# A change to a kernel

A Trainium2 kernel in raw Bass. Each change is traced through the code before it is run; then its result is given, and at the end why.

## The inputs

The reference program's inputs, by name, type and shape:

~~~text
x: float32 [16, 256, 256]
ctx_1024: float32 [16, 77, 256]
L0_attn_w_qkv: float32 [768, 256]
L0_attn_w_out: float32 [256, 256]
L0_attn_b_out: float32 [256]
L0_xattn_Wq: float32 [256, 256]
L0_xattn_bq: float32 [256]
L0_xattn_Wk: float32 [256, 256]
L0_xattn_bk: float32 [256]
L0_xattn_Wv: float32 [256, 256]
L0_xattn_bv: float32 [256]
L0_ffn_ln1_weight: float32 [256]
L0_ffn_ln1_bias: float32 [256]
L0_ffn_ln2_weight: float32 [256]
L0_ffn_ln2_bias: float32 [256]
L0_ffn_qkv_weight: float32 [384, 256]
L0_ffn_proj_weight: float32 [256, 256]
L0_ffn_router_weight: float32 [8, 256]
L0_ffn_moe_w1: float32 [8, 256, 512]
L0_ffn_moe_w2: float32 [8, 512, 256]
~~~

## The kernel

This version passes the check below. Parts that the changes do not touch are left out, as marked.

~~~python
from contextlib import ExitStack
import numpy as np
import concourse.bass as bass
from concourse import mybir
F32 = mybir.dt.float32
F32R = mybir.dt.float32r
BF16 = mybir.dt.bfloat16
I32 = mybir.dt.int32
U32 = mybir.dt.uint32
ALU = mybir.AluOpType
ACT = mybir.ActivationFunctionType
AX = mybir.AxisListType.X
P = 128
B, N, D = 16, 256, 256
TOKENS = B * N
C = D // P
T = N // P
HD = 16
CTX = 77
H, KV = 16, 4
REP = H // KV
NI = 4
SENDS = 3
GROUPS = TOKENS // P // NI
TILES = TOKENS // P
E, F = 8, 512
K4 = F // P
SEGMENT = TOKENS + P
ROW = D + 5
MOE_TILES = 2 * TOKENS // P + E - 1
REGION_START, REGION_KB = 143328, 84
EPS = 1e-5
LOW = -1e38
BIG = 3.4028234663852886e38
class Steps:
    def __init__(self, eng, sem):
        self.eng, self.sem, self.base, self.n = eng, sem, 0, 0
    def mark(self, ins):
        ins.then_inc(self.sem, 1)
        self.n += 1
        return self.base + self.n
    def need(self, value):
        self.eng.wait_ge(self.sem, value)
    def need_apart(self, value):
        wait_apart(self.eng, self.sem, value)
    def chain(self, ins):
        self.need(self.mark(ins))
    def repeat(self, count, per):
        entry = self.base + self.n
        with self.eng.Fori(0, count) as j:
            self.base, self.n = j * per + entry, 0
            yield j
            assert self.n == per, f"{self.n} steps a turn"
        self.base, self.n = entry + count * per, 0
def wait(eng, sem, value):
    if not isinstance(value, int) or value > 0:
        eng.wait_ge(sem, value)
def wait_apart(eng, sem, value):
    eng.wait_ge(sem, value)
    eng.nop(nofuse=True)
def bcast(ap, shape):
    return ap.to_broadcast(shape)
class Batch:
    def __init__(self, turn, par):
        self.turn, self.par, self.n = turn, par, turn * 2 + par
    def off(self, d):
        return Batch(self.turn + (self.par + d) // 2, (self.par + d) % 2)
    @property
    def there(self):
        return not isinstance(self.n, int) or 0 <= self.n < B
def upto(n):
    return min(n, B) if isinstance(n, int) else n
class Memory:
    def __init__(self, nc, stack, prefix):
        self.nc, self.stack, self.prefix = nc, stack, prefix
    def sb(self, name, shape, dt=F32):
        return self.stack.enter_context(self.nc.sbuf_tensor(f"{self.prefix}_{name}", shape, dt))
    def ps(self, name, shape):
        return self.stack.enter_context(self.nc.psum_tensor(f"{self.prefix}_{name}", shape, F32))
    def sem(self, name):
        return self.stack.enter_context(self.nc.semaphore(f"{self.prefix}_{name}"))
# ... lines 82 to 87 left out
def layer_norm_stats(steps, nc, rows, stats, mv, to_pool):
    k = rows.shape[1]
    for t in range(k):
        last = steps.mark(nc.vector.bn_stats(stats[:, t, :], rows[:, t, :]))
# ... lines 92 to 97 left out
def context_keys(nc, mem_all, dram, const, kept):
    KEYS = B * CTX
# ... lines 100 to 103 left out
    with ExitStack() as stack:
# ... lines 105 to 112 left out
        wk_in, wq_in, biases_in = m.sem("wk_in"), m.sem("wq_in"), m.sem("biases_in")
        ctx_in = [m.sem(f"ctx_in{i}") for i in range(PIECES)]
        bq_cols, piece_mm = m.sem("bq_cols"), m.sem("piece_mm")
        weights_high, weights_split = m.sem("weights_high"), m.sem("weights_split")
        act_read, dve_read = m.sem("act_read"), m.sem("dve_read")
        w_parts = {SPLIT_AFTER + 2 * c: ("w_qkv", slice(c, c + 1)) for c in range(C)} | {SPLIT_AFTER + 2 * C: ("w_out", slice(0, C))}
        part_in = [m.sem(f"part_in{i}") for i in range(C + 1)]
# ... lines 120 to 122 left out
        def wait_read(eng, n):
            eng.wait_ge(dve_read if n % 2 else act_read, n // 2 + 1)
        with nc.Block() as block:
            @block.sync
            def _(sp):
                sp.dma_start(w_k[:, :, :], dram["xw_k"]).then_inc(wk_in, 16)
                for ch in range(PIECES):
                    cols = slice(ch * CH, (ch + 1) * CH)
# ... lines 131 to 139 left out
            def _(act):
# ... lines 141 to 145 left out
                for n in range(0, len(pieces), 2):
                    kind, o, ch = pieces[n]
                    cols = slice(ch * CH, (ch + 1) * CH)
# ... lines 149 to 161 left out
            def _(dve):
                dve.wait_ge(biases_in, 32)
                nc.vector.tensor_copy(b_q_cols[:, :, :], bcast(b_q[:, :].unsqueeze(2), [P, C, P])).then_inc(bq_cols, 1)
                for n in range(1, len(pieces), 2):
                    kind, o, ch = pieces[n]
                    cols = slice(ch * CH, (ch + 1) * CH)
# ... lines 168 to 181 left out
            def _(pe):
                pe.wait_ge(wk_in, 16)
                for n, (kind, o, ch) in enumerate(pieces):
                    cols = slice(ch * CH, (ch + 1) * CH)
# ... lines 186 to 203 left out
def two_attentions(nc, mem_all, dram, const, kept, keep):
    with ExitStack() as stack:
        m = Memory(nc, stack, "at")
# ... lines 207 to 209 left out
        resid, x2_out = keep["resid"], keep["x2_out"]
# ... lines 211 to 234 left out
        prob_t = m.sb("prob_t", [CTX, T, P])
        x2 = [m.sb(f"x2_{i}", [P, T, D + 1]) for i in range(2)]
        s = [m.sb(f"s{i}", [P, T, D]) for i in range(2)]
        stats = [m.sb(f"stats{i}", [P, T, 6]) for i in range(2)]
        mv = [m.sb(f"mv{i}", [P, T, 2]) for i in range(2)]
        var = [m.sb(f"var{i}", [P, T]) for i in range(2)]
        scaled_mean, shift = m.sb("scaled_mean", [P, T]), m.sb("shift", [P, T])
        own_var = m.sb("own_var", [P, T])
        rstd = [m.sb(f"rstd{i}", [P, T]) for i in range(2)]
        p_sum = p_x1 = m.ps("p_sum_x1", [P, C, N])
        p_q = p_s = m.ps("p_q_s", [P, C, N])
        p_kv = [m.ps(f"p_kv{t}", [P, 2 * D]) for t in range(T)]
        p_num = [m.ps("p_num_v", [P, 2 * D]), m.ps("p_num_p", [P, 2 * D])]
        p_v, p_p = p_num
        p_out = p_att = m.ps("p_out_att", [P, 2, D])
        p_o = m.ps("p_o", [P, T, D])
        x_t_in = kept["x_t_in"]
        x_tok_in, ctx_in = ([m.sem(f"{n}{i}") for i in range(2)] for n in ("x_tok_in", "ctx_in"))
        s_ready, var_ready, var_done, rstd_ready = (
            [m.sem(f"{n}{i}") for i in range(2)] for n in ("s_ready", "var_ready", "var_done", "rstd_ready"))
        (ones_set, q_mm, kv_mm, sum_mm, num_mm, out_mm, q_exp, kv_act, att_mm, q_ready, k_ready, diag_ready, att_ready, att_high, att_split, x_high,
         x_split,
         bias_added, x1_ready, x1_bv_ready, x1_t_mm, s_mm, p_t_mm, v_mm, o_mm, x1_t_ready, sc_ready, exp_done,
         prob_t_ready, xv_ready, x2_ready, mean_scaled, shift_ready, own_var_step, x2_scale_ready, dve_step) = (m.sem(n) for n in (
# ... lines 259 to 264 stand in the diff
            for j in repeat(B // 2 - 3):
                step(Batch(j + 2, 0))
                step(Batch(j + 2, 1))
            for b in range(B - 2, B + 3):
                step(Batch(b // 2, b % 2))
        def plain_repeat(eng):
            def repeat(count):
                with eng.Fori(0, count) as j:
                    yield j
            return repeat
        with nc.Block() as block:
            @block.sync
            def _(sp):
                def load_x_t(k):
                    wait(sp, x_split, k.n - 1)
                    sp.dma_start(x_t[k.par][:, :, :], dram["x_t"][:, :, bass.ds(k.n * N, N)]).then_inc(x_t_in[k.par], 16)
                def load_later_weights():
                    for name in ("ln1_w", "ln1_b", "ln2_w", "ln2_b"):
                        sp.dma_start(keep[name][:, :], dram[name]).then_inc(keep["weights_in"], 16)
                    for name in ("w_qkv2", "w_router"):
                        sp.dma_start(keep[name][:, :, :], dram[name]).then_inc(keep["weights_in"], 16)
                    for half in range(2):
                        sp.dma_start(keep["w_proj"][half * P // 2:(half + 1) * P // 2, :, :], dram["w_proj"])\
                          .then_inc(keep["weights_in"], 16)
                def load_experts(k):
                    sp.dma_start(keep["w1"][:, k.n:k.n + 1, :], dram["moe_w1_rows"][:, k.n:k.n + 1, :])\
                      .then_inc(keep["experts_in"], 16)
                    sp.dma_start(keep["w2"][:, 2 * k.n:2 * k.n + 2, :], dram["moe_w2_rows"][:, 2 * k.n:2 * k.n + 2, :])\
                      .then_inc(keep["experts_in"], 16)
                def load_rows(k):
                    if k.off(2).there:
                        load_x_t(k.off(2))
                    wait(sp, s_ready[0], k.n - 1)
                    sp.dma_start(x_tok[k.par][:, :, :], dram["x_rows"][:, bass.ds(k.n * T, T), :])\
                      .then_inc(x_tok_in[k.par], 16)
                def load_context(k):
                    wait(sp, v_mm, k.n - 1)
                    sp.dma_start(ctx_b[k.par][:, :, :], dram["ctx_t"][:, :, bass.ds(k.n * CTX, CTX)])\
                      .then_inc(ctx_in[k.par], 16)
                    load_experts(k)
# ... lines 305 to 313 stand in the diff
                load_later_weights()
                for n in range(2, B + 4):
                    if n < B:
                        load_rows(Batch(n // 2, n % 2))
                    if n >= 4:
                        place_rows(Batch((n - 4) // 2, n % 2))
                    if n < B:
                        load_context(Batch(n // 2, n % 2))
            @block.gpsimd
            def _(pool):
                for i in range(2):
                    ins = nc.gpsimd.memset(v[i][:, :, :, P:P + 1], 1.0)
                ins.then_inc(ones_set, 1)
                pool.wait_ge(weights_in, 48)
                def root(which, turns):
                    wait_apart(pool, var_ready[which], turns)
                    nc.gpsimd.tensor_scalar(var[which][:, :], mv[which][:, :, 1], EPS, None, ALU.add).then_inc(var_done[which], 1)
                    pool.wait_ge(var_done[which], turns)
                    nc.gpsimd.tensor_tensor(rstd[which][:, :], var[which][:, :], const["minus_half"][:, 0:T], ALU.pow)\
                      .then_inc(rstd_ready[which], 1)
                def x_low(k):
                    pool.wait_ge(x_high, k.n + 1)
                    nc.gpsimd.tensor_tensor(x_lo[k.par][:, :, :], x_t[k.par][:, :, :], x_hi[k.par][:, :, :].bitcast(F32),
                                            ALU.subtract).then_inc(x_split, 1)
                def step(k):
# ... lines 339 to 351 left out
                    if old.there:
# ... lines 353 to 364 left out
                        wait(pool, x2_out[old.par], old.turn * T * 16)
                        nc.gpsimd.tensor_tensor(x2[old.par][:, :, D], own_var[:, :], const["minus_half"][:, 0:T], ALU.pow)\
                          .then_inc(x2_scale_ready, 1)
                x_low(Batch(0, 0))
                pipeline(step, plain_repeat(pool))
            @block.scalar
            def _(act):
# ... lines 372 to 392 left out
                    nc.scalar.activation(att_hi[:, :, :], p_att[:, :, :], ACT.Copy).then_inc(att_high, 1)
                def x1_t_copy(k):
                    act.wait_ge(x1_t_mm, k.n + 1)
                    wait(act, s_mm, k.n)
                    nc.scalar.activation(x1_t[:, :, :], p_x1[:, :, :], ACT.Copy).then_inc(x1_t_ready, 1)
                def exponentials(k):
                    act.wait_ge(sc_ready, k.n + 1)
                    wait(act, p_t_mm, k.n)
                    for t in range(T):
                        nc.scalar.activation(prob[:, t, :], sc[:, t, :], ACT.Exp, bias=top[:, t:t + 1],
                                             accum_out=total[k.par][:, t:t + 1]).then_inc(exp_done, 1)
                def prob_t_copy(k):
                    act.wait_ge(p_t_mm, k.n + 1)
                    wait(act, o_mm, k.n)
                    nc.scalar.activation(prob_t[:, :, :], p_p[0:CTX, 0:T * P].rearrange("p (t n) -> p t n", t=T),
                                         ACT.Copy).then_inc(prob_t_ready, 1)
                def xv_copy(k):
                    act.wait_ge(v_mm, k.n + 1)
                    nc.scalar.activation(xv[:, :], p_v[0:CTX, 0:D], ACT.Copy).then_inc(xv_ready, 1)
                def normalise_and_store(k):
                    wait(act, x2_out[k.par], k.turn * T * 16)
                    act.wait_ge(shift_ready, k.n + 1)
                    for t in range(T):
                        ins = nc.scalar.activation(x2[k.par][:, t, 0:D], s[1][:, t, :], ACT.Identity,
                                                   bias=shift[:, t:t + 1], scale=rstd[1][:, t:t + 1])
                    ins.then_inc(x2_ready, 1)
                def step(k):
                    ahead, nxt, pre, old, older = k.off(2), k.off(1), k.off(-1), k.off(-2), k.off(-3)
                    if old.there:
                        prob_t_copy(old)
                        xv_copy(old)
                    if older.there:
                        normalise_and_store(older)
                    if nxt.there:
                        q_features(nxt)
                    if pre.there:
                        x1_t_copy(pre)
                    if nxt.there:
                        kv_features(nxt, 0)
                    if k.there:
                        high_att(k)
                    if ahead.there:
                        high_x(ahead)
                    if pre.there:
                        exponentials(pre)
                    if nxt.there:
# ... lines 439 to 444 stand in the diff
                def q_combine(k):
                    dve.wait_ge(q_exp, k.n + 1)
                    wait(dve, num_mm, k.n - 1)
                    nc.vector.scalar_tensor_tensor(q[k.par][:, :, :].rearrange("p c n -> p (c n)"), e_q[:, :], 1.0, r_q[:, :],
                                                   ALU.min, ALU.add).then_inc(q_ready, 1)
                def k_combine(n):
                    dve.wait_ge(kv_act, n.n * T + T)
                    wait(dve, sum_mm, n.n - 1)
                    nc.vector.scalar_tensor_tensor(k[n.par][:, :, :], e_k[:, :, :], 1.0, r_k[:, :, :],
                                                   ALU.min, ALU.add).then_inc(k_ready, 1)
                def diagonal(n):
                    dve.wait_ge(sum_mm, n.n + 1)
                    wait(dve, num_mm, n.n)
                    blocks = bcast(const["head_mask"][:, :].unsqueeze(2), [P, 8, HD])
                    for c in range(C):
                        steps.mark(nc.vector.tensor_tensor(kv_sum[:, c, 0:P].rearrange("p (h d) -> p h d", d=HD),
                                                           p_sum[:, c, 0:P].rearrange("p (h d) -> p h d", d=HD),
                                                           blocks, ALU.mult))
                    for c in range(C):
                        ins = nc.vector.tensor_scalar(kv_sum[:, c, P:], const["head_mask"][:, :], p_sum[:, c, P:P + 1],
                                                      None, ALU.mult)
                    ins.then_inc(diag_ready, 1)
                def divide(n):
# ... lines 468 to 495 left out
                def sum_2(n):
# ... lines 497 to 500 left out
                    wait(dve, x2_ready, n.n)
# ... lines 502 to 552 left out
            def _(pe):
                def project_q(n):
# ... lines 555 to 557 left out
                    for o in range(C):
                        cols = slice(o * P, (o + 1) * P)
# ... lines 560 to 563 left out
                def project_kv(n, t):
                    wait(pe, kv_act, (n.n - 1) * T + t + 1)
                    rows = slice(t * P, (t + 1) * P)
                    split_products(nc, p_kv[t][:, :], [
                        ((x_hi[n.par][:, c, rows], x_lo[n.par][:, c, rows]), (w_qkv_hi[:, c, D:], w_qkv_lo[:, c, D:]))
# ... lines 569 to 598 left out
                def project_out(n):
                    pe.wait_ge(att_split, n.n + 1)
                    for t in range(T):
                        rows = slice(t * P, (t + 1) * P)
                        ins = split_products(nc, p_out[:, t, :], [
                            ((att_hi[:, c, rows], att_lo[:, c, rows]), (w_out_hi[:, c, :], w_out_lo[:, c, :]))
# ... lines 605 to 674 left out
class Banks:
    def __init__(self, m, name, banks, order):
        self.banks = banks
        self.full = [m.sem(f"{name}_full{i}") for i in range(len(banks))]
        self.free = [m.sem(f"{name}_free{i}") for i in range(len(banks))]
# ... lines 680 to 688 left out
    def wait_full(self, eng, *what):
        bank, turn = self.turn(*what)
        eng.wait_ge(self.full[bank], turn + 1)
    def read(self, eng, *what):
        self.wait_full(eng, *what)
        bank, _ = self.turn(*what)
        return self.banks[bank], self.free[bank]
    def wait_read(self, eng, *what):
        bank, turn = self.turn(*what)
        eng.wait_ge(self.free[bank], turn + 1)
class Region:
    def __init__(self, nc, start, kbytes):
        self.nc, self.start, self.end = nc, start, start + kbytes * 1024
    def place(self, name, kbyte, shape, dt=F32):
        offset = self.start + int(kbyte * 1024)
        assert offset + 4 * int(np.prod(shape[1:])) <= self.end
        return self.nc.alloc_sbuf_tensor_at(f"region_{name}", shape, dt, offset=offset)
def part(words, at, *dims):
    size = int(np.prod(dims))
    names = [f"d{i}" for i in range(len(dims))]
    return words[:, at:at + size].rearrange(f"p ({' '.join(names)}) -> p {' '.join(names)}", **dict(zip(names, dims)))
class ExpertWeights:
    def __init__(self, nc, m, keep, w1_hi, w2_hi):
        self.nc, self.keep = nc, keep
        self.high = {"w1": w1_hi, "w2": w2_hi}
        self.low = {n: keep[n][:, :, :].bitcast(F32R) for n in ("w1", "w2")}
        self.per = {"w1": C, "w2": K4}
        self.high_made = {n: m.sem(f"{n}_high") for n in ("w1", "w2")}
        self.split = {n: m.sem(f"{n}_split") for n in ("w1", "w2")}
    def make_high(self, name, e):
        rows = slice(e * self.per[name], (e + 1) * self.per[name])
        self.nc.scalar.activation(self.high[name][:, rows, :], self.keep[name][:, rows, :], ACT.Copy).then_inc(self.high_made[name], 1)
    def make_low(self, dve, name, e):
        dve.wait_ge(self.high_made[name], e + 1)
        rows = slice(e * self.per[name], (e + 1) * self.per[name])
        self.nc.vector.tensor_tensor(self.low[name][:, rows, :], self.keep[name][:, rows, :],
                                     self.high[name][:, rows, :].bitcast(F32), ALU.subtract).then_inc(self.split[name], 1)
def second_half(nc, dram, const, keep):
    with ExitStack() as stack:
        m = Memory(nc, stack, "half")
        place = Region(nc, REGION_START, REGION_KB).place
        keep["place"] = place
        keep["banks"] = [m.ps(f"bank{i}", [P, 512]) for i in range(8)]
        weights = ExpertWeights(nc, m, keep, place("w1_hi", 0, [P, E * C, F], F32R), place("w2_hi", 32, [P, E * K4, D], F32R))
        early = range(E - 1)
        attention = batch_axis_attention(nc, Memory(nc, stack, "ba"), dram, const, keep, weights, early)
        moe = experts(nc, Memory(nc, stack, "ex"), dram, const, keep, weights)
# ... lines 736 to 762 left out
def batch_axis_attention(nc, m, dram, const, keep, weights, early):
    BLK = P // B
    HALF = P // 2
    w_qkv, w_proj, w_router, ln1_w, ln1_b, ln2_w, ln2_b = (
        keep[n] for n in ("w_qkv2", "w_proj", "w_router", "ln1_w", "ln1_b", "ln2_w", "ln2_b"))
# ... lines 768 to 771 left out
    place = keep["place"]
    xh1 = place("xh1", 28, [P, NI, D])
    xn_t = place("xn_t", 32, [P, C, NI * P])
    q_t = [place(f"q_t{i}", 36 + 4 * i, [P, 2, BLK, REP, B]) for i in range(2)]
    k_diag = [place(f"k_diag{i}", 44 + 4 * i, [P, 2, BLK, KV, B]) for i in range(2)]
    v_turned = place("v_turned", 52, [P, BLK, 2, KV, B])
    v_diag = [place(f"v_diag{i}", 56 + 4 * i, [P, BLK, P]) for i in range(2)]
    prob = [place(f"prob{i}", 64 + 2 * i, [P, 32, B]) for i in range(2)]
    top, total, rec = ([m.sb(f"{n}{i}", [P, 32]) for i in range(2)] for n in ("top", "total", "rec"))
    prob_t = place("prob_t", 68, [P, 2, 4, P])
    o_t = place("o_t", 72, [P, REP, 2, P])
    h_rows = place("h_rows", 76, [P, NI, D])
    xh2_t = place("xh2_t", 80, [P, C, NI, P])
# ... lines 785 to 792 left out
    place = m.sb("place", [P, NI, E])
# ... lines 794 to 796 left out
    tokens = m.sb("tokens", [P, TILES])
    tail_no = m.sb("tail_no", [P, 1])
    xh2, slot_u, count, experts, segments, one_e, tile_no, tail = (
        keep[n] for n in ("xh2", "slot_u", "count", "experts", "segments", "one_e", "tile_no", "tail"))
    resid, x2_out = keep["resid"], keep["x2_out"]
# ... lines 802 to 813 left out
    s = {n: m.sem(n) for n in names}
    keep["keep_done"] = s["keep_done"]
    def gpsimd_program(pool):
# ... lines 817 to 829 left out
        nc.gpsimd.iota(tokens[:, :], [[1, TILES]], base=0, channel_multiplier=TILES,
# ... lines 831 to 840 left out
            steps.chain(nc.gpsimd.tensor_tensor(mean[:, :], mv_h[:, :, 0], rstd_h[:, :], ALU.mult))
            nc.gpsimd.tensor_scalar(shift_h[:, :], mean[:, :], -1.0, None, ALU.mult).then_inc(s["h_rstd"], 1)
        def scatter(g, tiles):
            wait_apart(pool, s["slots_ready"], g + 1)
            send_rows(nc, dram, keep, g, tiles)
        def residual(g):
            pool.wait_ge(s["h_ready"], 2 * g + 2)
            for i in range(2):
                rows = resid[:, g * NI + 2 * i:g * NI + 2 * i + 2, 0:D]
                nc.gpsimd.tensor_tensor(rows, rows, h_rows[:, 2 * i:2 * i + 2, :], ALU.add).then_inc(s["keep_done"], 1)
        for n in range(1, GROUPS):
            if there(n - 3):
                scatter(n - 3, range(0, 3))
            root(n - 1)
            residual(n - 1)
            if there(n - 3):
                scatter(n - 3, range(3, NI))
        scatter(GROUPS - 3, range(0, 3))
        root(GROUPS - 1)
        scatter(GROUPS - 3, range(3, NI))
        scatter(GROUPS - 2, range(NI))
        scatter(GROUPS - 1, range(NI))
        residual(GROUPS - 1)
# ... lines 864 to 870 stand in the diff
        def first_rows(g):
            if g >= 1:
                for c in range(C):
                    bank_of.wait_full(act, "x", g - 1, c)
            for u in range(NI):
                rows = resid[:, g * NI + u, :]
                ins = nc.scalar.activation(xh1[:, u, :], rows[:, 0:D], ACT.Identity, scale=rows[:, D:D + 1])
            ins.then_inc(s["xh1_ready"], 1)
        def second_rows(g):
            wait(act, keep["scattered"][g % SENDS], g // SENDS * NI * 2 * 16)
            if g >= SENDS:
                for c in range(C):
                    bank_of.wait_full(act, "h", g - SENDS, c)
            act.wait_ge(s["h_rstd"], g + 1)
            for u in range(NI):
                ins = nc.scalar.activation(xh2[g % SENDS][:, u, 0:D], h_rows[:, u, :], ACT.Identity,
                                           bias=shift_h[:, u:u + 1], scale=rstd_h[:, u:u + 1])
            ins.then_inc(s["xh2_ready"], 1)
        def turned(g, what, out, scale, bias, ready):
            for c in range(C):
                bank, free = bank_of.read(act, what, g, c)
                nc.scalar.activation(out[:, c], bank[:, :], ACT.Identity, bias=bias[:, c:c + 1], scale=scale[:, c:c + 1])\
                  .then_inc(free, 1)
        def x_turned(g):
            if g >= 1:
                for j in range(2):
                    bank_of.wait_full(act, "q", g - 1, j)
# ... lines 898 to 920 left out
              .then_inc(free, 1)
        def values(g, j):
            bank, free = bank_of.read(act, "v", g, j)
            if g >= 2:
                for y in range(2):
                    bank_of.wait_full(act, "o", g - 2, y)
            nc.scalar.activation(v_diag[g % 2][:, 4 * j:4 * j + 4, :], bank[:, :].rearrange("p (b n) -> p b n", n=P),
                                 ACT.Copy).then_inc(free, 1)
        def outputs(g, y):
            bank, free = bank_of.read(act, "o", g, y)
            if g >= 1:
                for i in range(2):
                    bank_of.wait_full(act, "a", g - 1, i)
            nc.scalar.activation(o_t[:, :, y, :].rearrange("p r (b t) -> p b r t", b=BLK),
                                 bank[:, :].rearrange("p (b r t) -> p b r t", b=BLK, r=REP), ACT.Copy).then_inc(free, 1)
        def gates(g):
            act.wait_ge(s["shifted_ready"], g + 1)
            nc.scalar.activation(shifted[:, :, :], shifted[:, :, :], ACT.Exp).then_inc(s["gates_exp"], 1)
        for n in range(-2, GROUPS):
            if there(n - 2):
                h_turned(n - 2)
            if there(n):
                exponential(n, 0)
# ... lines 944 to 949 stand in the diff
            if there(n):
                prob_turned(n, 0)
                prob_turned(n, 1)
            if there(n + 2):
                x_turned(n + 2)
            if there(n):
                outputs(n, 0)
                outputs(n, 1)
            if there(n + 1):
                values(n + 1, 0)
                values(n + 1, 1)
            if there(n - 2):
                gates(n - 2)
            if there(n - 1):
                second_rows(n - 1)
        h_turned(GROUPS - 2)
        gates(GROUPS - 2)
        second_rows(GROUPS - 1)
        weights.make_high("w1", E - 1)
        weights.make_high("w2", 0)
        h_turned(GROUPS - 1)
        for e in range(1, 4):
            weights.make_high("w2", e)
        gates(GROUPS - 1)
        nc.scalar.activation(gelu_sample[:, :], one_e[:, :], ACT.Gelu_apprx_tanh)
        for e in range(4, E):
            weights.make_high("w2", e)
    def vector_program(dve):
# ... lines 978 to 982 left out
        def keys(g):
# ... lines 984 to 988 left out
            for ip in range(2):
                src = bank[:, ip * P:(ip + 1) * P].rearrange("p (b t) -> p b t", b=BLK).unsqueeze(2)
                ins = nc.vector.tensor_tensor(k_diag[g % 2][:, ip, :, :, :], bcast(src, [P, BLK, KV, B]),
                                              bcast(own_kv[:, :].unsqueeze(1).unsqueeze(3), [P, BLK, KV, B]), ALU.mult)
# ... lines 993 to 995 left out
        def values(g):
# ... lines 997 to 1000 left out
            for ip in range(2):
                src = bank[:, 256 + ip * P:256 + (ip + 1) * P].rearrange("p (b t) -> p b t", b=BLK).unsqueeze(2)
                ins = nc.vector.tensor_tensor(v_turned[:, :, ip, :, :], bcast(src, [P, BLK, KV, B]),
                                              bcast(own_kv[:, :].unsqueeze(1).unsqueeze(3), [P, BLK, KV, B]), ALU.mult)
# ... lines 1005 to 1009 left out
        def score_top(g, i):
            bank, free = bank_of.read(dve, "s", g, i)
            scores = bank[:, :].rearrange("p (n t) -> p n t", t=B)
# ... lines 1013 to 1015 left out
            shifted_scores = steps.mark(nc.vector.tensor_tensor(
                prob[i][:, :, :], scores, bcast(top[i][:, :].unsqueeze(2), [P, 32, B]), ALU.subtract))
# ... lines 1018 to 1020 left out
        def normalise_prob(g, i):
# ... lines 1022 to 1024 left out
            nc.vector.tensor_tensor(prob[i][:, :, :], prob[i][:, :, :],
                                    bcast(rec[i][:, :].unsqueeze(2), [P, 32, B]), ALU.mult).then_inc(s["prob_ready"], 1)
        added = {}
        def add(g, i):
# ... lines 1029 to 1032 left out
            x = resid[:, g * NI:(g + 1) * NI, 0:D].rearrange("p (y i) d -> p y i d", i=2)[:, :, i, :]
# ... lines 1034 to 1037 left out
        def route_pick(g):
# ... lines 1039 to 1056 left out
            rows = xh2[g % SENDS]
            chosen = rows[:, :, D + 1:D + 3]
            steps.mark(nc.vector.tensor_copy(rows[:, :, D:D + 1], tokens[:, g * NI:(g + 1) * NI].unsqueeze(2)))
            steps.chain(nc.vector.tensor_copy(chosen, best_at[:, :, 0:2]))
            for k in range(2):
                last = steps.mark(nc.vector.tensor_tensor(hot[:, :, k, :], bcast(chosen[:, :, k:k + 1], [P, NI, E]),
                                                          bcast(experts[:, :].unsqueeze(1), [P, NI, E]), ALU.is_equal))
            steps.need(last)
            nc.vector.tensor_tensor(picked[:, 0:NI, :], hot[:, :, 0, :], hot[:, :, 1, :], ALU.add)\
                .then_inc(s["picked_ready"], 1)
        def route_slots(g):
            dve.wait_ge(s["gates_exp"], g + 1)
            steps.chain(nc.vector.tensor_reduce(gate_sum[:, :], shifted[:, :, 0:E], AX, ALU.add))
            steps.chain(nc.vector.reciprocal(gate_rec[:, :], gate_sum[:, :]))
            steps.mark(nc.vector.tensor_tensor(xh2[g % SENDS][:, :, D + 3:D + 5], shifted[:, :, E:E + 2],
                                               bcast(gate_rec[:, :].unsqueeze(2), [P, NI, 2]), ALU.mult))
            dve.wait_ge(s["place_mm"], g + 1)
            places = p_r[:, NI * E:(2 * NI + 1) * E].rearrange("p (u e) -> p u e", e=E)
            steps.chain(nc.vector.tensor_tensor(place[:, :, :], places[:, 0:NI, :],
                                                bcast(count[:, :].unsqueeze(1), [P, NI, E]), ALU.add))
            steps.mark(nc.vector.tensor_tensor(count[:, :], places[:, NI, :], count[:, :], ALU.add))
            steps.chain(nc.vector.tensor_tensor(place[:, :, :], place[:, :, :],
                                                bcast(segments[:, :].unsqueeze(1), [P, NI, E]), ALU.add))
            steps.chain(nc.vector.tensor_tensor(masked[:, :, :, :], bcast(place[:, :, :].unsqueeze(2), [P, NI, 2, E]),
# ... lines 1081 to 1087 stand in the diff
        for n in range(-1, GROUPS):
            if there(n):
                score_top(n, 0)
                score_top(n, 1)
                normalise_prob(n, 0)
                normalise_prob(n, 1)
# ... lines 1094 to 1099 stand in the diff
                route_pick(n - 2)
                if n == GROUPS - 1:
                    route_slots(n - 2)
            if there(n):
                add(n, 0)
                add(n, 1)
            if there(n - 2) and n < GROUPS - 1:
                route_slots(n - 2)
        second_statistics(GROUPS - 1)
        route_pick(GROUPS - 2)
        route_slots(GROUPS - 2)
        weights.make_low(dve, "w1", E - 1)
        weights.make_low(dve, "w2", 0)
        route_pick(GROUPS - 1)
        route_slots(GROUPS - 1)
    def tensor_program(pe):
        ident = const["identity"]
        pe.wait_ge(keep["weights_in"], 128)
        def turn_rows(g, what, ready, rows):
            pe.wait_ge(ready, g + 1)
            for c in range(C):
                bank, full = bank_of.fill(pe, what, g, c)
                for u in range(NI):
                    ins = nc.tensor.transpose(bank[:, u * P:(u + 1) * P], rows[:, u, c * P:(c + 1) * P], ident[:, :])
# ... lines 1124 to 1141 left out
        def scores(g):
# ... lines 1143 to 1148 left out
            for b2 in range(BLK // 2):
                for ip in range(2):
                    cols = slice((b2 * 2 + ip) * HALF, (b2 * 2 + ip + 1) * HALF)
                    for x in range(2):
                        for i, (bank, full) in enumerate(fills):
                            half = slice(HALF * i, HALF * (i + 1))
# ... lines 1155 to 1176 left out
        def outputs(g):
# ... lines 1178 to 1181 left out
            for b in range(BLK):
                for i in range(2):
                    for y, (bank, full) in enumerate(fills):
                        half = slice(HALF * y, HALF * (y + 1))
# ... lines 1186 to 1190 left out
        def attended(g):
# ... lines 1192 to 1194 left out
            for y in range(2):
                for r in range(REP):
                    for i, (bank, full) in enumerate(fills):
                        half = slice(HALF * i, HALF * (i + 1))
# ... lines 1199 to 1250 left out
def experts(nc, m, dram, const, keep, weights):
    count, experts, segments, one_e, tile_no = (keep[n] for n in ("count", "experts", "segments", "one_e", "tile_no"))
    n_tiles, up_to, before = m.sb("n_tiles", [P, E]), m.sb("up_to", [P, E]), m.sb("before", [P, E])
    tail_row, tail_i = m.sb("tail_row", [P, E]), m.sb("tail_i", [P, E], I32)
    count_i, tiles_i = m.sb("count_i", [P, E], I32), m.sb("tiles_i", [P, E], I32)
    place, xh2 = keep["place"], [rows[:, :, :].rearrange("p u d -> p (u d)") for rows in keep["xh2"]]
    wide, tables = place("wide", 68, [P, MOE_TILES, E]), place("tables", 70.25, [P, 6, MOE_TILES])
    hot_t, en_small = place("hot_t", 72, [P, MOE_TILES, E]), place("en_small", 74.25, [P, 22 * 4])
    skip_f, own_f, row_at, expert_f = (tables[:, i, :] for i in range(4))
    expert_i, first_i = (tables[:, i, :].bitcast(I32) for i in (4, 5))
    w1, w2 = keep["w1"], keep["w2"]
    w1_hi, w2_hi, w1_lo, w2_lo = weights.high["w1"], weights.high["w2"], weights.low["w1"], weights.low["w2"]
    xm = [part(xh2[0], i * ROW, ROW) for i in range(2)]
    xm_t = [part(xh2[0], 2 * ROW + i * C * P, C, P) for i in range(2)]
    x_hi, x_lo = ([place(f"x_{name}{i}", at + i, [P, C, P], F32R) for i in range(2)] for name, at in (("hi", 64), ("lo", 66)))
    hid_hi, hid_lo = ([place(f"hid_{name}{i}", at + 2 * i, [P, K4, P], F32R) for i in range(2)] for name, at in (("hi", 76), ("lo", 80)))
# ... lines 1267 to 1280 left out
    s = {n: m.sem(n) for n in names}
    xm_in = [m.sem(f"xm_in{i}") for i in range(2)]
    ym_out = [m.sem(f"ym_out{i}") for i in range(2)]
    LAST = MOE_TILES - 1
    HALVES = (slice(0, K4 // 2), slice(K4 // 2, K4))
# ... lines 1286 to 1288 left out
    TURNS = [(0, 2), (2, 2)] + [(first, WIDEST) for first in range(4, TILES - 4, WIDEST)] + [(TILES - 4, 2), (TILES - 2, 2)]
    y_rows = w1[:, :, :].rearrange("p k f -> p (k f)").rearrange("p (i k t d) -> p i k t d", i=DEPTH, k=2, d=D)
# ... lines 1291 to 1294 left out
    var_ready, var_done, rstd_ready, shift_ready, out_ready = (
        m.sem(n) for n in ("var_ready", "var_done", "rstd_ready", "shift_ready", "out_ready"))
    y_in = [m.sem(f"y_in{i}") for i in range(DEPTH)]
    out_stored = [m.sem(f"out_stored{i}") for i in range(OUTS)]
    def store(eng, j):
        first, wide = TURNS[j]
        eng.wait_ge(out_ready, j + 1)
        eng.dma_start(dram["out_group"][:, :, first:first + wide, :], out_rows[:, j % OUTS, 0:wide, :])\
           .then_inc(out_stored[j % OUTS], 16)
    def end_sync(sp):
        for par in range(2):
# ... lines 1306 to 1328 left out
    def end_vector(dve, steps):
# ... lines 1330 to 1337 left out
        for j, (first, wide) in enumerate(TURNS):
            i, par = j % DEPTH, j % 2
            rows, more = y_rows[:, i, 0, 0:wide, :], y_rows[:, i, 1, 0:wide, :]
            dve.wait_ge(y_in[i], (j // DEPTH + 1) * 32)
            steps.chain(V.tensor_tensor(rows, rows, more, ALU.add))
            steps.chain(V.tensor_tensor(rows, rows, keep["resid"][:, first:first + wide, 0:D], ALU.add))
            wait(dve, shift_ready, j - 1)
            layer_norm_stats(steps, nc, rows, en_stats[par], en_mv[par], var_ready)
# ... lines 1346 to 1370 left out
    def plain_repeat(eng):
        def repeat(count):
            with eng.Fori(0, count) as j:
                yield j
        return repeat
    def store_tails(eng, first, past):
        eng.wait_ge(s["tails_ready"], 1)
        with eng.Fori(first, past) as e:
            row = eng.value_load(tail_i[0:1, bass.ds(e, 1)], min_val=0, max_val=E * SEGMENT - P)
            eng.dma_start(dram["dispatched"][bass.ds(row, P), :], keep["tail"][:, :]).then_inc(s["tails_out"], 16)
# ... lines 1381 to 1435 left out
        def step(turn, t, par, more=True):
# ... lines 1437 to 1445 left out
    def vector_program(dve):
# ... lines 1447 to 1473 left out
        for e in range(1, E // 2):
            weights.make_low(dve, "w2", e)
# ... lines 1476 to 1508 left out
        def first(turn, t, par):
# ... lines 1510 to 1512 left out
            for e in range(E // 2, E):
                weights.make_low(dve, "w2", e)
# ... lines 1515 to 1519 left out
        def step(turn, t, par, more=True):
# ... lines 1521 to 1533 left out
    def tensor_program(pe):
# ... lines 1535 to 1548 left out
        def turn_hidden(t, par):
            pe.wait_ge(s["hid_ready"], t + 1)
            wait(pe, s["hid_split"], 2 * t)
            for half in range(2):
                for c in range(K4 // 2):
                    cols = slice((half * K4 // 2 + c) * P, (half * K4 // 2 + c + 1) * P)
# ... lines 1555 to 1568 left out
        def first(turn, t, par):
# ... lines 1570 to 1573 left out
            pe.wait_ge(weights.split["w1"], E)
# ... lines 1575 to 1578 left out
            pe.wait_ge(weights.split["w2"], E)
        def step(turn, t, par, more=True):
# ... lines 1581 to 1593 left out
def constants(nc, m, dram):
# ... lines 1595 to 1604 left out
    row_i, row_f, col_f, limit = m.sb("row_i", [P, 1], I32), m.sb("row_f", [P, 1]), m.sb("col_f", [P, B]), m.sb("limit", [P, B])
    identity, head_mask, prefix = const["identity"], const["head_mask"], const["prefix"]
    step, dve_step = m.sem("const_step"), m.sem("const_dve_step")
    with nc.Block() as block:
        @block.gpsimd
        def _(pool):
# ... lines 1611 to 1616 left out
            nc.gpsimd.iota(col_f[:, :], [[1, B]], base=0, channel_multiplier=0,
# ... lines 1618 to 1630 left out
        def _(dve):
            steps = Steps(dve, dve_step)
            dve.wait_ge(step, 11)
            steps.chain(nc.vector.tensor_scalar(row_i[:, :], row_i[:, :], B - 1, None, ALU.bitwise_and))
            steps.chain(nc.vector.tensor_copy(row_f[:, :], row_i[:, :]))
            steps.chain(nc.vector.tensor_scalar(limit[:, :], col_f[:, :], row_f[:, 0:1], None, ALU.is_le))
            steps.chain(nc.vector.tensor_scalar(limit[:, :], limit[:, :], -1.0, -LOW, ALU.add, ALU.mult))
            steps.mark(nc.vector.tensor_copy(const["hidden_keys"][:, :].rearrange("p (n t) -> p n t", t=B),
                                             bcast(limit[:, :].unsqueeze(1), [P, 32, B])))
            steps.mark(nc.vector.tensor_copy(const["ident_b"][:, :], identity[:, :]))
            steps.chain(nc.vector.tensor_tensor(const["own_kv"][:, :], head_mask[:, 0:KV], head_mask[:, KV:2 * KV], ALU.add))
    return const
def decoder_kernel(nc, dram):
    with ExitStack() as stack:
        m = Memory(nc, stack, "all")
        def scratch(name, shape):
            return nc.dram_tensor(name, shape, F32, kind="Internal").ap()
        rows = "(t p) d -> p t d"
        dram = dict(dram)
        dram["x_rows"] = dram["x"].rearrange(rows, p=P)
        dram["moe_w1_rows"] = dram["moe_w1"].rearrange("p e c f -> p (e c) f")
        dram["moe_w2_rows"] = dram["moe_w2"].rearrange("p e k h -> p (e k) h")
        dram["dispatched"] = scratch("dispatched", [E * SEGMENT, ROW])
        dram["results"] = scratch("results", [2 * TOKENS + P, D])
        dram["results_of"] = [dram["results"][k * TOKENS:(k + 1) * TOKENS, :].rearrange("(p i) d -> p i d", p=P)
                              for k in range(2)]
        dram["out_group"] = dram["out"].rearrange("(t b i) d -> b t i d", t=B, b=P // B)
        const = constants(nc, m, dram)
        keep = {"resid": m.sb("resid", [P, TILES, D + 1]), "x2_out": [m.sem(f"x2_out{i}") for i in range(2)],
                "w1": m.sb("w1", [P, E * C, F]), "w2": m.sb("w2", [P, E * K4, D]), "experts_in": m.sem("experts_in"),
                "w_qkv2": m.sb("w_qkv2", [P, C, (REP + 2) * KV * HD]),
                "w_proj": m.sb("w_proj", [P, REP, D]), "w_router": m.sb("w_router", [P, C, E]), "weights_in": m.sem("weights_in")}
        keep |= {name: m.sb(name, [P, C]) for name in ("ln1_w", "ln1_b", "ln2_w", "ln2_b")}
        with ExitStack() as attention_stack:
            n = Memory(nc, attention_stack, "shared")
            kept = {"w_qkv_hi": n.sb("w_qkv_hi", [P, C, 3 * D], F32R), "w_qkv_lo": n.sb("w_qkv_lo", [P, C, 3 * D], F32R),
                    "w_out_hi": n.sb("w_out_hi", [P, C, D], F32R), "w_out_lo": n.sb("w_out_lo", [P, C, D], F32R),
                    "w_v": n.sb("w_v", [P, C, D]),
                    "x_t": [n.sb(f"x_t{i}", [P, C, N]) for i in range(2)], "x_t_in": [n.sem(f"x_t_in{i}") for i in range(2)],
                    "b_out": n.sb("b_out", [P, D]), "b_v": n.sb("b_v", [P, D]), "qk": n.sb("qk", [P, C, B * CTX]),
                    "k_bias": n.sb("k_bias", [P, B * CTX]), "weights_in": n.sem("weights_in")}
            context_keys(nc, m, dram, const, kept)
            two_attentions(nc, m, dram, const, kept, keep)
        keep |= {
            "xh2": [m.sb(f"xh2{i}", [P, NI, ROW]) for i in range(SENDS)],
            "slot_u": [m.sb(f"slot_u{i}", [P, NI, 2], U32) for i in range(SENDS)],
            "count": m.sb("count", [P, E]),
            "experts": m.sb("experts", [P, E]),
            "segments": m.sb("segments", [P, E]),
            "one_e": m.sb("one_e", [P, E]),
            "tile_no": m.sb("tile_no", [P, MOE_TILES]),
            "tail": m.sb("tail", [P, ROW]),
            "scattered": [m.sem(f"scattered{i}") for i in range(SENDS)],
        }
        second_half(nc, dram, const, keep)
def kernel(x, ctx_1024, L0_attn_w_qkv, L0_attn_w_out, L0_attn_b_out, L0_xattn_Wq, L0_xattn_bq, L0_xattn_Wk, L0_xattn_bk,
# ... lines 1687 to 1696 left out
    def heads_by_turn(rows):
        return rows.reshape(KV, REP, HD, D).transpose(1, 0, 2, 3).reshape(H * HD, D)
# ... lines 1699 to 1731 left out
    return r.results[0]["out_0_dram"].reshape(B, N, D)
~~~

## The check

Each version is built for the chip and then run in the instruction-level simulator with its race detector on. The run must end, and the outputs must be finite and agree with the reference within bounds. A version can fail by a data race, a semaphore race, a deadlock, NaN or inf, wrong values, a read of memory that it has not written, or a refusal by the build. The simulator fills memory that was never written with NaN and refuses most reads of bytes that still belong to an earlier tile.

## Change 1, to the kernel above

~~~diff
--- before.py
+++ after.py
@@ -259,6 +259,9 @@
              "ones_set", "q_mm", "kv_mm", "sum_mm", "num_mm", "out_mm", "q_exp", "kv_act", "att_mm", "q_ready", "k_ready",
              "diag_ready", "att_ready", "att_high", "att_split", "x_high", "x_split", "bias_added", "x1_ready", "x1_bv_ready", "x1_t_mm", "s_mm", "p_t_mm", "v_mm",
              "o_mm", "x1_t_ready", "sc_ready", "exp_done", "prob_t_ready", "xv_ready", "x2_ready", "mean_scaled", "shift_ready", "own_var_step", "x2_scale_ready", "dve_step"))
+        def place(eng, k, t):
+            eighths = slice(t * P // T + k.n, (t + 1) * P // T, B)
+            eng.dma_start(resid[eighths, :, :], x2[k.par][:, t, :]).then_inc(x2_out[k.par], 16)
         def pipeline(step, repeat):
             for b in range(-1, 4):
                 step(Batch(b // 2, b % 2))
@@ -305,9 +308,8 @@
                 def place_rows(k):
                     sp.wait_ge(x2_ready, k.n + 1)
                     sp.wait_ge(x2_scale_ready, k.n + 1)
-                    for t in range(T):
-                        eighths = slice(t * P // T + k.n, (t + 1) * P // T, B)
-                        sp.dma_start(resid[eighths, :, :], x2[k.par][:, t, :]).then_inc(x2_out[k.par], 16)
+                    for t in range(T if k.n < B - 1 else T // 2):
+                        place(sp, k, t)
                 for n in range(2):
                     load_rows(Batch(0, n))
                     load_context(Batch(0, n))
@@ -439,6 +441,10 @@
                         kv_features(nxt, 1)
                 high_x(Batch(0, 0))
                 pipeline(step, plain_repeat(act))
+                act.wait_ge(x2_ready, B)
+                act.wait_ge(x2_scale_ready, B)
+                for t in range(T // 2, T):
+                    place(act, Batch((B - 1) // 2, (B - 1) % 2), t)
             @block.vector
             def _(dve):
                 steps = Steps(dve, dve_step)
@@ -864,7 +870,7 @@
     def scalar_program(act):
         act.wait_ge(keep["weights_in"], 128)
         act.wait_ge(keep["experts_in"], 32 * B)
-        for e in early:
+        for e in early[:2]:
             weights.make_high("w1", e)
         for par in range(2):
             act.wait_ge(x2_out[par], B // 2 * T * 16)
@@ -944,6 +950,9 @@
                 exponential(n, 1)
             if there(n + 2):
                 first_rows(n + 2)
+            if n < 0:
+                for e in early[2:4] if n == -2 else early[4:]:
+                    weights.make_high("w1", e)
             if there(n + 1):
                 queries(n + 1, 0)
                 queries(n + 1, 1)
@@ -1081,7 +1090,7 @@
                                                 hot[:, :, :, :], ALU.mult))
             steps.chain(nc.vector.tensor_reduce(slot[:, :, :], masked[:, :, :, :], AX, ALU.add))
             nc.vector.tensor_copy(slot_u[g % SENDS][:, :, :], slot[:, :, :]).then_inc(s["slots_ready"], 1)
-        for e in early:
+        for e in early[:4]:
             weights.make_low(dve, "w1", e)
         for par in range(2):
             dve.wait_ge(x2_out[par], B // 2 * T * 16)
@@ -1094,6 +1103,9 @@
             if there(n + 1):
                 keys(n + 1)
                 values(n + 1)
+            if n == -1:
+                for e in early[4:]:
+                    weights.make_low(dve, "w1", e)
             if there(n - 1):
                 second_statistics(n - 1)
             if there(n - 2):
~~~

### Trace

1. The diff, hunk by hunk.
 - Hunk 1 adds `place(eng, k, t)` in `two_attentions`: one DMA from `x2[k.par][:, t, :]` to `resid[eighths, :, :]`, adding 16 to `x2_out[k.par]`.
 - Hunk 2: SP's `place_rows` calls it for `range(T if k.n < B - 1 else T // 2)`.
 - Hunk 3: after its pipeline ACT waits for `x2_ready` and `x2_scale_ready` at B, then places t in `range(T // 2, T)` for batch 15.
 - Hunks 4 and 5: ACT makes w1 high parts 0, 1 before the `x2_out` waits, 2, 3 at n = -2, and 4, 5, 6 at n = -1.
 - Hunks 6 and 7: DVE makes w1 low parts 0..3 before its `x2_out` waits and 4..6 at n = -1. These touch `w1_hi`, `keep["w1"]`, `high_made["w1"]` and `split["w1"]`.

2. Coverage of the placing. T = 256/128 = 2 and B = 16. SP's n runs from 4 to 19, so k.n runs 0..15 as Python integers. For k.n = 0, 7 and 14 the range is 2. For k.n = 15 it is 1, so SP places t = 0 and ACT places t = 1. `Batch((B - 1) // 2, (B - 1) % 2)` is Batch(7, 1), n = 15. The slice for t = 1 is 64 + 15 to 128 by 16: partitions 79, 95, 111, 127. For t = 0 it is 15, 31, 47, 63. The source is 128 rows of 257 and the destination 4 x 32 x 257, both 32896 elements. No row is missed or written twice.

3. Is the operand legal from ACT? The Trainium skill's DMA page gives ACT as an HWDGE issuer for plain copies; it bars cast, accumulate and PSUM on that path. Both sides are F32 in SBUF. The partition step sits in dim 0 on both sides. The number of short runs is far below 65,535 per engine. Legal.

4. Who writes x2[1][:, 1, :] before ACT's DMA reads it? Columns 0..255 come from ACT's `normalise_and_store`, whose last activation does `ins.then_inc(x2_ready, 1)`. Column 256 comes from Pool's `tensor_tensor(x2[old.par][:, :, D], ...)`, which increments `x2_scale_ready`. Issue order on ACT's queue would not establish completion, but `act.wait_ge(x2_ready, B)` does. The last pipeline step is b = 18, where `older` is 15, so 16 increments exist. The activation for t = 1 itself carries that increment. `act.wait_ge(x2_scale_ready, B)` covers Pool's column with the same count SP needs for k.n = 15. Both sources are closed.

5. Could ACT's new waits hang? Pool's last x2 step needs `x2_out[1]` at 7 * 2 * 16 = 224, the seven odd batches 1..13, all placed by SP in full. ACT's normalise of batch 15 needs the same 224. Neither needs ACT's new DMA. SP's place of batch 13 waits on `x2_ready` 14 and `x2_scale_ready` 14, both earlier. No cycle.

6. Can two issuers now meet a wait on `x2_out[1]` wrongly? The skill warns that DMAs sharing a semaphore can fill a smaller count early. The 224 waits are the exposed ones. SP's batch 15 DMA issues after `x2_ready` 16 and `x2_scale_ready` 16, hence after ACT's and Pool's 224 waits have passed; ACT's DMA has the same two waits before it. Thus no batch 15 increment can meet a 224 wait. The waits in the second half are for `B // 2 * T * 16` = 256, and the total is 7 * 32 + 16 + 16 = 256: every increment from both queues is required. The order of the two DMAs does not matter.

7. The DMA may be in flight when the second half begins. Is any pre-wait write newly exposed? It reads the same x2 bytes and writes the same `resid` bytes that SP's former last DMA did. ACT's writes before its 256 waits shrink from w1_hi kilobytes 0..28 to 0..8. DVE's pre-wait low parts go to `keep["w1"]`, allocated beside `resid`, outside the attention stack. The set of early writes only shrinks, so nothing new lies in the DMA's path. `first_rows` and DVE's `add` read `resid` after their 256 waits; Pool's `residual` comes through `h_ready`. `x2_out` belongs to `keep` and survives the stack.

8. Which parts get made, and in what order? `early` is range(7). ACT: `early[:2]` is 0, 1; at n = -2 `early[2:4]` is 2, 3; at n = -1 `early[4:]` is 4, 5, 6. The conditional binds as the whole iterable, and `n < 0` limits it to those two trips. Part 7 follows in the tail. `high_made` therefore still rises in index order, and `make_low`'s `wait_ge(high_made, e + 1)` names the right part. DVE: 0..3, then 4..6 at n = -1 only, then 7. The split total is 4 + 3 + 1 = 8 = E, as `pe.wait_ge(weights.split["w1"], E)` needs.

9. Deadlock, first place: DVE's low parts 2 and 3 precede its `x2_out` waits and need `high_made` at 4. ACT reaches that after its own 256 waits and `first_rows(0)`. Those waits hang on DMAs already issued in the attention block, and `first_rows(0)` skips the bank wait for g = 0. ACT needs nothing from DVE here. Closed.

10. Deadlock, second place: DVE at n = -1 runs `keys(0)`, `values(0)`, then needs `high_made` 5, 6, 7. ACT at n = -1 makes these after `first_rows(1)`, whose only waits are `wait_full(act, "x", 0, c)`, filled by PE from xh1 of group 0. At n = -2 ACT has already run `x_turned(0)`, so the input for keys is supplied before the new block. ACT's `queries(0, ...)` and `values(0, ...)` come after it and cannot hold it. DVE's keys and values bodies are partly left out, but they precede DVE's new waits and follow the unchanged order. PE's unseen order does not depend on the high parts until the experts stage. No cycle appears.

11. Does running these parts later meet reused bytes? Part e of w1_hi is 2 rows of 2 KiB, so parts 2..6 cover kilobytes 8..28 of the region. `xh1` begins at 28, `xn_t` at 32, and the other printed buffers lie above. An unseen buffer in 0..28 would already have destroyed high parts made earlier and read only in the experts stage. Part 6 ends exactly where xh1 begins: [24, 28) against [28, 32). No overlap.

12. Sources of the late parts: `act.wait_ge(keep["experts_in"], 32 * B)` stands before all high parts and requires all 512, so every expert load has landed. `make_low` overwrites `keep["w1"]` for part e only after `make_high` of e has completed and signalled. `y_rows` reuses w1 only at the end of the experts stage, after PE's `split` wait for E. Closed.

13. Neighbours on the engines. On ACT the new copies touch neither xh1 nor any bank, and Copy is a filler function in every table set. On DVE `make_low` has its own semaphore and adds nothing to `steps`, so marked values keep their counts. Its operands start at partition 0, so the two-quadrant rule is not met.

14. Weighing: no fault follows from the printed lines. The riskiest new access is ACT's DMA read of `x2[1][:, 1, :]`; it is closed by `act.wait_ge(x2_ready, B)` with `act.wait_ge(x2_scale_ready, B)`, and its completion by the 256 waits. The remaining doubt is an unseen use of `early` or of `high_made`. The forecast is that the version passes.

Verdict before the run: it passes the check (chance of passing: 92 in 100).

### Result

The version passed the check. It also gave the right result on a Trainium2 chip.

## Why change 1 passed

A near version was refused by the build:

~~~text
AssertionError: Cannot rearrange SBTensorHandle or PSumTensorHandle across different partitions
  line 280, in two_attentions: @block.sync
  line 324, in _: place_rows(Batch((n - 4) // 2, n % 2))
  line 314, in place_rows: at, rows = placing(k, t, slots)
  line 265, in placing: return resid[eighths, slots, :], x2[k.par][:, t, :].rearrange("(s u) d -> s u d", u=TILES)[:, slots, :]
~~~

From that version to this one (the hunks that bear on the fault; 7 others are left out):

~~~diff
--- before.py
+++ after.py
@@ -261,7 +260,7 @@
              "diag_ready", "att_ready", "att_high", "att_split", "x_high", "x_split", "bias_added", "x1_ready", "x1_bv_ready", "x1_t_mm", "s_mm", "p_t_mm", "v_mm",
              "o_mm", "x1_t_ready", "sc_ready", "exp_done", "prob_t_ready", "xv_ready", "x2_ready", "mean_scaled", "shift_ready", "own_var_step", "x2_scale_ready", "dve_step"))
-        def placing(k, t, slots):
+        def place(eng, k, t):
             eighths = slice(t * P // T + k.n, (t + 1) * P // T, B)
-            return resid[eighths, slots, :], x2[k.par][:, t, :].rearrange("(s u) d -> s u d", u=TILES)[:, slots, :]
+            eng.dma_start(resid[eighths, :, :], x2[k.par][:, t, :]).then_inc(x2_out[k.par], 16)
         def pipeline(step, repeat):
             for b in range(-1, 4):
@@ -310,8 +309,6 @@
                     sp.wait_ge(x2_ready, k.n + 1)
                     sp.wait_ge(x2_scale_ready, k.n + 1)
-                    slots = slice(0, TILES if k.n < B - 1 else FIRST_SLOTS)
-                    for t in range(T):
-                        at, rows = placing(k, t, slots)
-                        sp.dma_start(at, rows).then_inc(x2_out[k.par], 16)
+                    for t in range(T if k.n < B - 1 else T // 2):
+                        place(sp, k, t)
                 for n in range(2):
                     load_rows(Batch(0, n))
~~~

The most fragile spot is the last batch's transfer, now split over two queues. `range(T if k.n < B - 1 else T // 2)` leaves SP t = 0 and `range(T // 2, T)` gives ACT t = 1. Each transfer moves a whole slice, `x2[k.par][:, t, :]`, and adds 16 to `x2_out[1]`. The seven earlier odd batches give 7 * 32 = 224, and 224 + 16 + 16 = 256 is exactly `B // 2 * T * 16`, so both the ACT and the DVE program wait for both queues. ACT's read is ordered behind its producers by its waits for `x2_ready` and `x2_scale_ready` at B.

The near version split the batch by token slots instead. It wrote `.rearrange("(s u) d -> s u d", u=TILES)[:, slots, :]` on `x2[k.par][:, t, :]`. Dim 0 there is the 128 partitions, so this splits them into 4 x 32 and puts part of the partition index in a later dim. The builder's message refuses that, at `placing`, called from `place_rows`. The Trainium skill's SBUF page gives the matching chip rule: an operand's partitions come from dim 0 alone. Its DMA page says such a DMA builds and mis-addresses; here the builder stopped it first. Splitting by t needs no view across partitions, since t is a free dim of x2 and only the partition slice of `resid` changes.

The trace in hindsight. The forecast was right. Steps 2 and 6 decided it: coverage 1 + 1 of T = 2, and 224 + 32 = 256; step 4 orders the source. Step 11 is false in "read only in the experts stage": `make_low` also reads `self.high[name][:, rows, :]`, and the DVE program of the attention stage calls it for w1 parts 0 to 7. The region conclusion does not depend on this, because parts 2 to 6 end at kilobyte 28. Step 10 rested on the left-out bodies of `keys` and `values` and on the unseen order of PE, and step 12 on left-out lines of the experts stage. The simulator run settles that no deadlock or race showed there; the separate chip run gave the right result.

To carry over. When one SBUF transfer is split over two issuing queues, check that the cut falls on a free dim or a plain partition slice, not on a rearranged partition dim, and that the final wait counts the increments of both queues.
